# A change to a kernel

A Trainium2 kernel in Tile for eight cores. Each change is traced through the code before it is run; then its result is given, and at the end why.

## The inputs

From the reference program:

~~~python
kernel_name = 'mk_sandwich_d1_jaxref_r4_061a62'
~~~

The reference program's inputs, by name, type and shape, before any split over the cores:

~~~text
L0_attn_hidden_states: bfloat16 [2, 1024, 512]
L0_attn_w_qkv: bfloat16 [512, 1536]
L0_attn_b_qkv: bfloat16 [1536]
L0_attn_w_proj: bfloat16 [512, 512]
L0_attn_b_proj: bfloat16 [512]
L0_ffn_gate_w: bfloat16 [8, 512]
L0_ffn_w1: bfloat16 [8, 352, 512]
L0_ffn_w2: bfloat16 [8, 512, 352]
L0_ffn_w3: bfloat16 [8, 352, 512]
L0_ffn_sw1: bfloat16 [352, 512]
L0_ffn_sw2: bfloat16 [512, 352]
L0_ffn_sw3: bfloat16 [352, 512]
L0_ffn_expert_bias: bfloat16 [8]
~~~

## The kernel

This version passes the check below.

~~~python
import numpy as np
import concourse.bass as bass
from concourse import mybir
BF = mybir.dt.bfloat16
F32 = mybir.dt.float32
ACTF = mybir.ActivationFunctionType
ALU = mybir.AluOpType
G8 = [list(range(8))]
NH = 16
def input_shard_spec():
    s8 = ("core_a", "core_b", "hbm")
    return {
        "L0_ffn_w1": (s8, None, None),
        "L0_ffn_w2": (s8, None, None),
        "L0_ffn_w3": (s8, None, None),
        "L0_ffn_sw1": (s8, None),
        "L0_ffn_sw2": (s8, None),
        "L0_ffn_sw3": (s8, None),
    }
def _bf_pieces(v):
    import ml_dtypes
    v = v.astype(np.float32)
    out = []
    for _ in range(3):
        p = v.astype(ml_dtypes.bfloat16)
        out.append(p)
        v = v - p.astype(np.float32)
    return out
def _alibi_tables():
    import ml_dtypes
    S = 1024
    ka = np.zeros((4, 128, S), ml_dtypes.bfloat16)
    qa = np.zeros((4, 128, S), ml_dtypes.bfloat16)
    start = 2.0 ** (-0.5)
    for g in range(4):
        for i in range(4):
            slope = np.float64(np.float32(start * start ** (4 * g + i)))
            v = np.float32(32.0 * slope * np.arange(S))
            vq = np.float32(32.0 * slope * (np.arange(S) + 64))
            for j, (p, pq) in enumerate(zip(_bf_pieces(v), _bf_pieces(vq))):
                r0 = (32, 0, 96, 64)[i] + j
                ka[g, r0] = p
                qa[g, r0] = 1.0
                ka[g, r0 + 3] = 1.0
                qa[g, r0 + 3] = -pq
    return ka, qa
def kernel(tc, ins, outs):
    import ml_dtypes
    nc = tc.nc
    x = ins["L0_attn_hidden_states"]
    out = outs[0]
    ka_np, qa_np = _alibi_tables()
    kqa_d = nc.inline_tensor(np.ascontiguousarray(np.stack([ka_np, qa_np], axis=2)), name="alibi_kq")
    mk = np.zeros((128, 132), np.float32)
    mk[:, 0:128] = np.eye(128)
    mk[:, 128] = (np.arange(128) // 32) % 2 == 0
    mk[:, 129] = 1 - mk[:, 128]
    mk[:, 130] = mk[:, 129]
    mk[:, 131] = mk[:, 128]
    cst_d = nc.inline_tensor(mk.astype(ml_dtypes.bfloat16), name="consts")
    from contextlib import ExitStack
    with ExitStack() as st:
        cp = st.enter_context(tc.sbuf_pool(name="const", bufs=1))
        pp = st.enter_context(tc.psum_pool(name="ps", bufs=2))
        fst = ExitStack()
        fp = fst.enter_context(tc.sbuf_pool(name="front", bufs=1))
        wp = fst.enter_context(tc.sbuf_pool(name="work", bufs=2))
        pid = nc.partition_id()
        b = pid // 4
        g = pid % 4
        xt = fp.tile([128, 8, 512], BF, name="xt")
        xf = x[:, :, :].rearrange("b s d -> (b s) d")
        def load_x(t0, n):
            nc.sync.dma_start(out=xt[:, t0:t0 + n, :],
                              in_=xf[bass.ds(b * 1024 + 128 * t0, 128 * n), :].rearrange("(t p) d -> p t d", p=128))
        w1n = fp.tile([128, 3, 512], BF, name="w1n")
        w3n = fp.tile([128, 3, 512], BF, name="w3n")
        def load_w(wn, nm, eng):
            eng.dma_start(out=wn[:, 0:2, :], in_=ins[nm][0, 0:256, :].rearrange("(r p) d -> p r d", p=128))
            eng.dma_start(out=wn[0:96, 2, :], in_=ins[nm][0, 256:352, :])
        cst = cp.tile([128, 132], BF, name="cst")
        nc.scalar.dma_start(out=cst[:], in_=cst_d[:, :])
        ident = cst[:, 0:128]
        load_w(w1n, "L0_ffn_w1", nc.scalar)
        warm = cp.tile([128, 8], F32, name="warm")
        load_x(0, 2)
        load_x(2, 2)
        bqk = cp.tile([128, 2, 1], BF, name="bqk")
        bv = ins["L0_attn_b_qkv"][:].rearrange("(j c o) -> j c o", j=3, o=1)
        for j in range(2):
            nc.gpsimd.dma_start(out=bqk[:, j, :], in_=bv[j, bass.ds(g * 128, 128), :])
        bvb = fp.tile([128, 128], BF, name="bvb")
        nc.gpsimd.dma_start(out=bvb[:], in_=bv[2, bass.ds(g * 128, 128), :].rearrange("c o -> o c").to_broadcast([128, 128]))
        wq = fp.tile([128, 4, 3, 128], BF, name="wq")
        wqv = ins["L0_attn_w_qkv"][:, :].rearrange("(k p) (j c) -> p k j c", p=128, j=3)
        for j in range(3):
            nc.sync.dma_start(out=wq[:, :, j, :], in_=wqv[:, :, j, bass.ds(g * 128, 128)])
        kqaug = fp.tile([128, 2, 1024], BF, name="kqaug")
        nc.sync.dma_start(out=kqaug[:], in_=kqa_d[:, :, :, :].rearrange("g p j s -> (g p) j s")[bass.ds(g * 128, 128), :, :])
        load_x(4, 2)
        load_x(6, 2)
        load_w(w3n, "L0_ffn_w3", nc.sync)
        s13n = fp.tile([44, 2, 512], BF, name="s13n")
        nc.sync.dma_start(out=s13n[:, 0, :], in_=ins["L0_ffn_sw1"][:, :])
        nc.sync.dma_start(out=s13n[:, 1, :], in_=ins["L0_ffn_sw3"][:, :])
        w2n = fp.tile([128, 4, 352], BF, name="w2n")
        nc.sync.dma_start(out=w2n[:], in_=ins["L0_ffn_w2"][0, :, :].rearrange("(r p) h -> p r h", p=128))
        s2n = fp.tile([64, 352], BF, name="s2n")
        nc.sync.dma_start(out=s2n[:], in_=ins["L0_ffn_sw2"][:, :])
        gn = cp.tile([8, 512], BF, name="gn")
        nc.sync.dma_start(out=gn[:], in_=ins["L0_ffn_gate_w"][:, :])
        wpj = cp.tile([128, 4, 512], BF, name="wpj")
        nc.sync.dma_start(out=wpj[:], in_=ins["L0_attn_w_proj"][:, :].rearrange("(k p) c -> p k c", p=128))
        bpj = cp.tile([128, 512], BF, name="bpj")
        ebias = cp.tile([128, 8], BF, name="ebias")
        nc.sync.dma_start(out=ebias[:], in_=ins["L0_ffn_expert_bias"][:].rearrange("(o c) -> o c", o=1).to_broadcast([128, 8]))
        xo = cp.tile([128, 2, 512], BF, name="xo")
        nc.sync.dma_start(out=xo[:], in_=x[:, bass.ds(pid * 128, 128), :].rearrange("b p d -> p b d"))
        mhalf = cp.tile([128, 8], F32, name="mhalf")
        nc.gpsimd.memset(mhalf[:], -0.5)
        nc.gpsimd.memset(bpj[:], 0.0)
        nc.sync.dma_start(out=bpj[0:1, :], in_=ins["L0_attn_b_proj"][:].rearrange("(o c) -> o c", o=1))
        V1 = fp.tile([128, 8, 4, 33], BF, name="V1")
        my2 = cp.tile([128, 3, 576], BF, name="my2")
        nc.gpsimd.memset(my2[:, 2, :], 0.0)
        row0 = cp.tile([128, 128], BF, name="row0")
        nc.gpsimd.memset(row0[:], 0.0)
        nc.gpsimd.memset(row0[0:1, :], 1.0)
        msk = fp.tile([128, 4], F32, name="msk")
        zz = fp.tile([128, 512], BF, name="zz")
        nc.vector.memset(zz[:], 0.0)
        nc.vector.memset(warm[:], 0.0)
        nc.vector.memset(V1[:, :, :, 32:33], 1.0)
        nc.scalar.activation(warm[:, 0:1], warm[:, 1:2], ACTF.Exp)
        nc.gpsimd.tensor_copy(msk[:], cst[:, 128:132])
        def stats(src, mv):
            s6 = wp.tile([128, 6], F32, name="bn6", tag="bn6", bufs=3)
            nc.vector.bn_stats(s6[:], src)
            nc.vector.bn_aggr(mv, s6[:])
        def rstd(out_, var, n):
            ve = wp.tile([128, 2], F32, name="ve", bufs=4)
            nc.vector.tensor_scalar(ve[:, 0:n], var, 1e-5, None, ALU.add)
            nc.gpsimd.tensor_tensor(out_, ve[:, 0:n], mhalf[:, 0:n], ALU.pow)
        xT = fp.tile([128, 4, 1024], BF, name="xT")
        qkT = fp.tile([128, 2, 2, 1024], BF, name="qkT")
        bxy = cp.tile([128, 2, 2], F32, name="bxy")
        aug = fp.tile([128, 2, 2, 1024], BF, name="aug")
        mvs = [fp.tile([128, 2, 2], F32, name=f"mv1_{c}") for c in range(4)]
        rs = [fp.tile([128, 2], F32, name=f"r1_{c}") for c in range(4)]
        xns = [fp.tile([128, 2, 512], BF, name=f"xn{c}") for c in range(4)]
        pqs = [None] * 4
        def f_stats(c):
            for i in range(2):
                stats(xt[:, 2 * c + i, :], mvs[c][:, i, :])
            rstd(rs[c][:], mvs[c][:, :, 1:2].rearrange("p a o -> p (a o)"), 2)
        def f_norm(c):
            for i in range(2):
                nc.vector.tensor_scalar(xns[c][:, i, :], xt[:, 2 * c + i, :], mvs[c][:, i, 0:1], rs[c][:, i:i + 1], ALU.subtract, ALU.mult)
        def f_tr(c):
            tg = dict(tag="big", bufs=3) if c < 2 else dict(tag="ms", bufs=1)
            pt = pp.tile([128, 2, 4, 128], BF, name="ptx", **tg)
            for i in range(2):
                for k in range(4):
                    nc.tensor.transpose(pt[:, i, k, :], xns[c][:, i, 128 * k:128 * k + 128], ident)
            dst = xT[:, :, 256 * c:256 * c + 256].rearrange("p k (i q) -> p i k q", i=2)
            if c == 1:
                nc.scalar.copy(dst, pt[:])
            else:
                nc.vector.tensor_copy(dst, pt[:])
        def f_proj(c, parts=(0, 1, 2)):
            cs = slice(256 * c, 256 * c + 256)
            if parts[0] == 0:
                pqs[c] = pp.tile([128, 4, 256], F32, name="pq", tag="big", bufs=3)
            pq = pqs[c]
            for j in parts:
                if j < 2:
                    for k in range(4):
                        nc.tensor.matmul(pq[:, j, :], wq[:, k, j, :], xT[:, k, cs], start=(k == 0), stop=(k == 3))
                else:
                    for i in range(2):
                        t = 2 * c + i
                        for k in range(4):
                            nc.tensor.matmul(pq[:, 2, 128 * i:128 * i + 128], xT[:, k, 128 * t:128 * t + 128], wq[:, k, 2, :],
                                             start=(k == 0), stop=(k == 3))
        def f_bias():
            for j in range(2):
                nc.gpsimd.tensor_scalar(bxy[:, j, :], msk[:, 0:2], bqk[:, j, :], None, ALU.mult)
        def f_aug(c0, c1):
            gs = slice(256 * c0, 256 * c1)
            for w in range(2):
                nc.scalar.activation(aug[:, 0, w, gs], kqaug[:, 1, gs], ACTF.Identity, scale=msk[:, 2 + w:3 + w], bias=bxy[:, 0, w:w + 1])
                nc.gpsimd.tensor_scalar(aug[:, 1, w, gs], kqaug[:, 0, gs], msk[:, 2 + w:3 + w], bxy[:, 1, w:w + 1], ALU.mult, ALU.add)
        def f_evac(c):
            cs = slice(256 * c, 256 * c + 256)
            pq = pqs[c]
            for w in range(2):
                for j in range(2):
                    nc.vector.scalar_tensor_tensor(qkT[:, j, w, cs], pq[:, j, :], msk[:, w:w + 1], aug[:, j, w, cs], ALU.mult, ALU.add)
            nc.vector.tensor_tensor(V1[:, 2 * c:2 * c + 2, :, 0:32],
                                    pq[:, 2, :].rearrange("p (t h d) -> p t h d", t=2, h=4),
                                    bvb[:].rearrange("p (o h d) -> p o h d", o=1, h=4).to_broadcast([128, 2, 4, 32]), ALU.add)
        attnT = cp.tile([128, 8, 128], BF, name="attnT")
        steps = [(c, kb) for c in range(4) for kb in range(2 * c + 2)]
        PTs, pvts, pvbs = {}, {}, {}
        def filler(n):
            c, kb = steps[n]
            if kb > 0:
                nc.tensor.matmul(pvbs[c][:, 264:456], zz[:, 0:128], zz[:, 0:192], start=False, stop=True, skip_group_check=True)
        def a_qk(n):
            c, kb = steps[n]
            off = max(0, kb - 2 * c) * 128
            PT = wp.tile([128, 4, 256], BF, name="PT", bufs=4)
            PTs[n] = PT
            sc = pp.tile([128, 4, 256], F32, name="sc", tag="big", bufs=3)
            ks = slice(128 * kb, 128 * kb + 128)
            qs = slice(256 * c + off, 256 * c + 256)
            for w in range(2):
                for rg in range(2):
                    hs = slice(64 * rg, 64 * rg + 64)
                    nc.tensor.matmul(sc[:, 2 * rg + w, off:], qkT[hs, 1, w, ks], qkT[hs, 0, w, qs], start=True, stop=True,
                                     tile_position=(64 * rg, 0), skip_group_check=True)
            nc.scalar.activation(PT[:, :, off:], sc[:, :, off:], ACTF.Exp, scale=1.0 / 32)
            if kb >= 2 * c:
                nc.gpsimd.affine_select(PT[:, :, off:off + 128], PT[:, :, off:off + 128], pattern=[[0, 4], [1, 128]],
                                        compare_op=ALU.is_ge, fill=0.0, base=0, channel_multiplier=-1)
        def a_pv(n):
            c, kb = steps[n]
            off = max(0, kb - 2 * c) * 128
            PT = PTs.pop(n)
            if kb == 0:
                pvbs[c] = pp.tile([128, 512], F32, name="pvt", tag="pv", bufs=1)
                pvts[c] = pvbs[c][:, 0:264].rearrange("p (j h d) -> p j h d", j=2, h=4)
            pvt = pvts[c]
            for j in range(off // 128, 2):
                for h in range(4):
                    nc.tensor.matmul(pvt[:, j, h, :], PT[:, h, 128 * j:128 * j + 128], V1[:, kb, h, :],
                                     start=(kb == 0 and j == 0 and h == 0), stop=(kb == 2 * c + j), skip_group_check=True)
        ans = {}
        def a_norm(c):
            pvt = pvts[c]
            rc = wp.tile([128, 2, 4, 1], F32, name="rc")
            nc.vector.reciprocal(rc[:], pvt[:, :, :, 32:33])
            an = wp.tile([128, 2, 4, 32], BF, name="an")
            ans[c] = an
            nc.vector.tensor_tensor(an[:], pvt[:, :, :, 0:32], rc[:].to_broadcast([128, 2, 4, 32]), ALU.mult)
        def a_out(c):
            pt = pp.tile([128, 2, 128], BF, name="pta", tag="ms", bufs=1)
            for j in range(2):
                nc.tensor.transpose(pt[:, j, :], ans[c][:, j, :, :].rearrange("p h d -> p (h d)"), ident)
            nc.vector.tensor_copy(attnT[:, 2 * c:2 * c + 2, :], pt[:])
        my13 = cp.tile([128, 4, 792], BF, name="my13")
        def weights13(a):
            wn = (w1n, w3n)[a]
            pt = pp.tile([128, 2, 4, 128], BF, name="ptw", tag="big", bufs=3)
            for r in range(2):
                for k in range(4):
                    nc.tensor.transpose(pt[:, r, k, :], wn[:, r, 128 * k:128 * k + 128], ident)
            nc.scalar.copy(my13[:, :, 352 * a:352 * a + 256].rearrange("p k (r c) -> p r k c", r=2), pt[:])
        def weights13b():
            pt = pp.tile([128, 2, 4, 128], BF, name="ptw2", tag="big", bufs=3)
            for a, wn in enumerate((w1n, w3n)):
                for k in range(4):
                    nc.tensor.transpose(pt[:, a, k, 0:96], wn[0:96, 2, 128 * k:128 * k + 128], ident[0:96, 0:96])
            nc.scalar.copy(my13[:, :, 0:704].rearrange("p k (a c) -> p a k c", a=2)[:, :, :, 256:352], pt[:, :, :, 0:96])
            pt = pp.tile([128, 2, 4, 44], BF, name="ptw3", tag="ms", bufs=1)
            for a in range(2):
                for k in range(4):
                    nc.tensor.transpose(pt[:, a, k, :], s13n[:, a, 128 * k:128 * k + 128], ident[0:44, 0:44])
            nc.scalar.copy(my13[:, :, 704:792].rearrange("p k (a c) -> p a k c", a=2), pt[:])
        def weights2(d):
            pt = pp.tile([128, 3, 128], BF, name="pt2", tag="ms", bufs=1)
            w = 128 if d < 4 else 64
            for h in range(3):
                n = 128 if h < 2 else 96
                src = w2n[:, d, 128 * h:128 * h + n] if d < 4 else s2n[:, 128 * h:128 * h + n]
                nc.tensor.transpose(pt[0:n, h, 0:w], src, ident[0:w, 0:w])
            nc.vector.tensor_copy(my2[:, 0:2, 128 * d:128 * d + w], pt[:, 0:2, 0:w])
            nc.vector.tensor_copy(my2[0:96, 2, 128 * d:128 * d + w], pt[0:96, 2, 0:w])
        all13 = [cp.tile([128, 8, 2 * 792], BF, name=f"all13_{i}") for i in range(2)]
        all2 = cp.tile([128, 8, 3 * 576], BF, name="all2")
        def gather(dst, src, stream):
            with tc.collective(replica_groups=G8, shared_outs=[dst], sems=1, stream=stream) as cc:
                (recv,) = cc.sems
                inc = cc.remote_dma_broadcast_einops(dst, src, remote_sem=recv, repeat="R p f -> S p R f")
                cc.wait_inc(recv, inc, acquire=[dst])
        W13 = [a[:].rearrange("p e (k c) -> p e k c", k=2) for a in all13]
        W2 = all2[:].rearrange("p e (k c) -> p e k c", k=3)
        gT = cp.tile([128, 4, 8], BF, name="gT")
        ET = mybir.EngineType
        with tc.manual_schedule(engines={ET.PE, ET.DVE, ET.Activation, ET.Pool}):
            def warmup(n, w=512):
                pw = pp.tile([128, 512], F32, name="pw", tag="ms", bufs=1)
                for _ in range(n):
                    nc.tensor.matmul(pw[:, 0:w], zz[:, 0:128], zz[:, 0:w], start=True, stop=True, skip_group_check=True)
            warmup(8)
            weights13(0)
            f_stats(0)
            f_stats(1)
            warmup(9)
            f_norm(0)
            f_tr(0)
            f_bias()
            f_norm(1)
            warmup(1)
            f_proj(0)
            f_aug(0, 1)
            f_tr(1)
            f_aug(1, 2)
            f_stats(2)
            f_evac(0)
            f_stats(3)
            f_proj(1)
            a_qk(0)
            a_qk(1)
            f_evac(1)
            with tc.collective(replica_groups=G8, shared_outs=[all13[0][:], all13[1][:]], sems=2) as cc:
                weights13(1)
                weights13b()
                f_norm(2)
                a_qk(2)
                a_qk(3)
                f_tr(2)
                f_norm(3)
                f_aug(2, 4)
                a_pv(0)
                a_pv(1)
                for i, (dst, src) in enumerate(((all13[0], my13[:, 0:2, :]), (all13[1], my13[:, 2:4, :]))):
                    inc = cc.remote_dma_broadcast_einops(dst[:], src.rearrange("p a c -> p (a c)"), remote_sem=cc.sems[i], repeat="R p f -> S p R f")
                    cc.wait_inc(cc.sems[i], inc, acquire=[dst[:]])
                a_norm(0)
                f_proj(2)
                f_tr(3)
                f_evac(2)
                for n in range(4, 20):
                    a_qk(n)
                    if n == 5:
                        f_proj(3)
                        f_evac(3)
                    if n >= 5:
                        filler(n - 3)
                        a_pv(n - 3)
                    if n == 7:
                        a_out(0)
                    if n - 3 in (5, 11):
                        a_norm(1 if n - 3 == 5 else 2)
                    if n - 4 in (5, 11):
                        a_out(1 if n - 4 == 5 else 2)
                    if 11 <= n < 16:
                        weights2(n - 11)
            a_pv(17)
            a_pv(18)
            a_pv(19)
            a_norm(3)
            a_out(3)
            recvT = cp.tile([128, 8, 128], BF, name="recvT")
            with tc.collective(replica_groups=G8, shared_outs=[recvT[:]], sems=1, stream="attn") as cc:
                (recv,) = cc.sems
                inc = cc.remote_dma_broadcast_einops(recvT[:], attnT[:], remote_sem=recv, rearrange="R p (S s) c -> S p (R s) c", sizes={"s": 1})
                cc.wait_inc(recv, inc, acquire=[recvT[:]])
            gather(all2[:], my2[:].rearrange("p a c -> p (a c)"), "w2")
        fst.close()
        cp = st.enter_context(tc.sbuf_pool(name="back", bufs=1))
        wp = st.enter_context(tc.sbuf_pool(name="work2", bufs=2))
        pt = pp.tile([128, 4, 8], BF, name="ptg", tag="ms", bufs=1)
        for k in range(4):
            nc.tensor.transpose(pt[:, k, :], gn[:, 128 * k:128 * k + 128], ident[0:8, 0:8])
        nc.vector.tensor_copy(gT[:], pt[:])
        def ln_stats(src):
            mv = wp.tile([128, 2], F32, name="mvx", bufs=4)
            stats(src, mv[:])
            r = wp.tile([128, 1], F32, name="rx", bufs=4)
            rstd(r[:], mv[:, 1:2], 1)
            return mv, r
        x2 = cp.tile([128, 2, 512], BF, name="x2")
        fin = cp.tile([128, 2, 8, 512], BF, name="fin")
        for t in range(2):
            py = pp.tile([128, 512], F32, name="py", tag="ms", bufs=1)
            nc.tensor.matmul(py[:], row0[:], bpj[:], start=True, stop=False)
            for k in range(4):
                nc.tensor.matmul(py[:], recvT[:, 4 * t + k, :], wpj[:, k, :], start=False, stop=(k == 3))
            mv, r = ln_stats(py[:])
            x1 = wp.tile([128, 512], F32, name="x1")
            nc.vector.tensor_scalar(x1[:], py[:], mv[:, 0:1], r[:], ALU.subtract, ALU.mult)
            nc.vector.tensor_tensor(x1[:], x1[:], xo[:, t, :], ALU.add)
            mv, r = ln_stats(x1[:])
            hf = wp.tile([128, 512], F32, name="hf")
            nc.vector.tensor_scalar(hf[:], x1[:], mv[:, 0:1], r[:], ALU.subtract, ALU.mult)
            hh = wp.tile([128, 2, 512], BF, name="hh")
            nc.vector.tensor_copy(hh[:, 0, :], hf[:])
            nc.vector.tensor_tensor(hh[:, 1, :], hf[:], hh[:, 0, :], ALU.subtract)
            hT = wp.tile([128, 8, 128], BF, name="hT")
            pt = pp.tile([128, 8, 128], BF, name="pth", tag="ms", bufs=1)
            for k in range(8):
                nc.tensor.transpose(pt[:, k, :], hh[:, k // 4, 128 * (k % 4):128 * (k % 4) + 128], ident)
            nc.vector.tensor_copy(hT[:], pt[:])
            pl = pp.tile([128, 8], F32, name="pl", tag="ms", bufs=1)
            for k in range(8):
                nc.tensor.matmul(pl[:], hT[:, k, :], gT[:, k % 4, :], start=(k == 0), stop=(k == 7))
            sg = wp.tile([128, 8], F32, name="sg")
            nc.scalar.activation(sg[:], pl[:], ACTF.Tanh, scale=0.5)
            nc.vector.tensor_scalar(sg[:], sg[:], 0.5, 0.5, ALU.mult, ALU.add)
            sb = wp.tile([128, 8], F32, name="sb")
            nc.vector.tensor_tensor(sb[:], sg[:], ebias[:], ALU.add)
            m8 = wp.tile([128, 8], F32, name="m8")
            nc.vector.max(m8[:], sb[:])
            coef = wp.tile([128, 8], F32, name="coef")
            nc.vector.scalar_tensor_tensor(coef[:], sb[:], m8[:, 1:2], sg[:], ALU.is_ge, ALU.mult)
            po = pp.tile([128, 512], F32, name="po", tag="pv", bufs=1)
            for e in range(9):
                pab = pp.tile([128, 2, 512], F32, name="pab", tag="big", bufs=3)
                for a in range(2):
                    for k in range(4):
                        if e < 8:
                            rhs = W13[k // 2][:, e, k % 2, 352 * a:352 * a + 352]
                        else:
                            rhs = W13[k // 2][:, :, k % 2, 704 + 44 * a:704 + 44 * a + 44]
                        nc.tensor.matmul(pab[:, a, 0:352], hT[:, k, :], rhs, start=(k == 0), stop=(k == 3))
                si = wp.tile([128, 352], BF, name="si")
                hd = wp.tile([128, 352], BF, name="hd")
                if e < 8:
                    nc.scalar.activation(si[:], pab[:, 0, 0:352], ACTF.Silu, scale=coef[:, e:e + 1])
                    nc.vector.scalar_tensor_tensor(hd[:], pab[:, 1, 0:352], coef[:, e:e + 1], si[:], ALU.mult, ALU.mult)
                else:
                    nc.scalar.activation(si[:], pab[:, 0, 0:352], ACTF.Silu)
                    nc.vector.tensor_tensor(hd[:], pab[:, 1, 0:352], si[:], ALU.mult)
                pt = pp.tile([128, 3, 128], BF, name="pthd", tag="ms", bufs=1)
                for m in range(3):
                    n = 128 if m < 2 else 96
                    nc.tensor.transpose(pt[0:n, m, :], hd[:, 128 * m:128 * m + n], ident)
                hdT = wp.tile([128, 3, 128], BF, name="hdT")
                nc.vector.tensor_copy(hdT[:, 0:2, :], pt[:, 0:2, :])
                nc.vector.tensor_copy(hdT[0:96, 2, :], pt[0:96, 2, :])
                for m in range(3):
                    n = 128 if m < 2 else 96
                    rhs = W2[0:n, e, m, 0:512] if e < 8 else W2[0:n, :, m, 512:576]
                    nc.tensor.matmul(po[:], hdT[0:n, m, :], rhs, start=(e == 0 and m == 0), stop=(e == 8 and m == 2))
            mv, r = ln_stats(po[:])
            xf2 = wp.tile([128, 512], F32, name="xf2")
            nc.vector.tensor_scalar(xf2[:], po[:], mv[:, 0:1], r[:], ALU.subtract, ALU.mult)
            nc.vector.tensor_tensor(x2[:, t, :], xf2[:], x1[:], ALU.add)
            gather(fin[:, t, :, :], x2[:, t, :], None)
            nc.sync.dma_start(out=out[t, :, :].rearrange("(s p) d -> p s d", p=128), in_=fin[:, t, :, :])
~~~

## The check

Each version is built for the chip and then run in the instruction-level simulator with its race detector on. The run must end, and the outputs must be finite and agree with the reference within bounds. A version can fail by a data race, a semaphore race, a deadlock, NaN or inf, wrong values, a read of memory that it has not written, or a refusal by the build. The simulator fills memory that was never written with NaN and refuses most reads of bytes that still belong to an earlier tile. Tile gives a tile its slot at its first write; tiles of one tag take their slots in the order in which the code first writes them, while other ready work may be reordered; a deadlock over slots is found when the kernel is built. The race detector takes semaphore waits and drains, with what follows from them, as order. Queue order serves between TensorE's matmuls and transposes, except in the row-tile case below; on another engine it does not order a compute instruction's write after an earlier compute instruction's read, whatever the distance. It also counts as data races, when nothing orders them, two engines on one PSUM bank and 32-partition quadrant, reads included; two matmuls from different row tiles of one tiling mode into one bank and quadrant; and two Pool instructions in which different Q7 cores both read or both write the same 16 partitions, the cores being counted from each operand's start partition. A wait on an engine's compute instruction covers its earlier compute instructions. Most reads of SBUF or PSUM bytes last written under another tensor's name are refused, padding included.

## Change 1, to the kernel above

~~~diff
--- before.py
+++ after.py
@@ -3,6 +3,7 @@
 from concourse import mybir
 BF = mybir.dt.bfloat16
 F32 = mybir.dt.float32
+I32 = mybir.dt.int32
 ACTF = mybir.ActivationFunctionType
 ALU = mybir.AluOpType
 G8 = [list(range(8))]
@@ -61,8 +62,8 @@
     from contextlib import ExitStack
     with ExitStack() as st:
         cp = st.enter_context(tc.sbuf_pool(name="const", bufs=1))
-        pp = st.enter_context(tc.psum_pool(name="ps", bufs=2))
         fst = ExitStack()
+        pp = fst.enter_context(tc.psum_pool(name="ps", bufs=2))
         fp = fst.enter_context(tc.sbuf_pool(name="front", bufs=1))
         wp = fst.enter_context(tc.sbuf_pool(name="work", bufs=2))
         pid = nc.partition_id()
@@ -126,6 +127,12 @@
         row0 = cp.tile([128, 128], BF, name="row0")
         nc.gpsimd.memset(row0[:], 0.0)
         nc.gpsimd.memset(row0[0:1, :], 1.0)
+        iotab = cp.tile([128, 256], BF, name="iotab")
+        iota8 = cp.tile([128, 8], F32, name="iota8")
+        iota5 = cp.tile([128, 512], F32, name="iota5")
+        ones = cp.tile([128, 128], BF, name="ones")
+        ltri = cp.tile([128, 128], BF, name="ltri")
+        sis = [cp.tile([128, 3, 256], BF, name=f"si{i}") for i in range(3)]
         msk = fp.tile([128, 4], F32, name="msk")
         zz = fp.tile([128, 512], BF, name="zz")
         nc.vector.memset(zz[:], 0.0)
@@ -347,10 +354,23 @@
                         a_out(1 if n - 4 == 5 else 2)
                     if 11 <= n < 16:
                         weights2(n - 11)
+                    if n == 16:
+                        pg = pp.tile([128, 4, 8], BF, name="ptg", tag="ms", bufs=1)
+                        for k in range(4):
+                            nc.tensor.transpose(pg[:, k, :], gn[:, 128 * k:128 * k + 128], ident[0:8, 0:8])
+                        nc.vector.tensor_copy(gT[:], pg[:])
+            nc.gpsimd.iota(iota5[:], [[1, 512]], base=0, channel_multiplier=0, allow_small_or_imprecise_dtypes=True)
+            nc.gpsimd.iota(iota8[:], [[1, 8]], base=0, channel_multiplier=0, allow_small_or_imprecise_dtypes=True)
+            nc.gpsimd.iota(iotab[:], [[1, 256]], base=0, channel_multiplier=0, allow_small_or_imprecise_dtypes=True)
+            nc.gpsimd.memset(ones[:], 1.0)
+            nc.gpsimd.affine_select(ltri[:], ones[:], pattern=[[1, 128]], compare_op=ALU.is_gt, fill=0.0, base=0, channel_multiplier=-1)
             a_pv(17)
             a_pv(18)
             a_pv(19)
             a_norm(3)
+            nc.scalar.activation(warm[:, 0:1], warm[:, 1:2], ACTF.Silu)
+            for i in range(3):
+                nc.vector.memset(sis[i][:], 0.0)
             a_out(3)
             recvT = cp.tile([128, 8, 128], BF, name="recvT")
             with tc.collective(replica_groups=G8, shared_outs=[recvT[:]], sems=1, stream="attn") as cc:
@@ -361,82 +381,243 @@
         fst.close()
         cp = st.enter_context(tc.sbuf_pool(name="back", bufs=1))
         wp = st.enter_context(tc.sbuf_pool(name="work2", bufs=2))
-        pt = pp.tile([128, 4, 8], BF, name="ptg", tag="ms", bufs=1)
-        for k in range(4):
-            nc.tensor.transpose(pt[:, k, :], gn[:, 128 * k:128 * k + 128], ident[0:8, 0:8])
-        nc.vector.tensor_copy(gT[:], pt[:])
-        def ln_stats(src):
-            mv = wp.tile([128, 2], F32, name="mvx", bufs=4)
-            stats(src, mv[:])
-            r = wp.tile([128, 1], F32, name="rx", bufs=4)
-            rstd(r[:], mv[:, 1:2], 1)
-            return mv, r
+        pp = st.enter_context(tc.psum_pool(name="ps2", bufs=1))
+        banks = [pp.tile([128, 512], F32, name=f"bank{i}") for i in range(6)]
+        turn = [0]
+        def bank(shape, dt=F32):
+            v = banks[turn[0] % 6][:]
+            turn[0] += 1
+            n = int(np.prod(shape[1:]))
+            v = v.bitcast(dt)[:, 0:n] if dt != F32 else v[:, 0:n]
+            if len(shape) == 3:
+                v = v.rearrange("p (a b) -> p a b", a=shape[1])
+            return v
+        nm = lambda m: 128 if m < 2 else 96
+        x1 = cp.tile([128, 2, 512], F32, name="x1")
+        hf = cp.tile([128, 2, 512], F32, name="hf")
+        hh = cp.tile([128, 2, 2, 512], BF, name="hh")
+        hT = cp.tile([128, 2, 8, 128], BF, name="hT")
         x2 = cp.tile([128, 2, 512], BF, name="x2")
         fin = cp.tile([128, 2, 8, 512], BF, name="fin")
-        for t in range(2):
-            py = pp.tile([128, 512], F32, name="py", tag="ms", bufs=1)
-            nc.tensor.matmul(py[:], row0[:], bpj[:], start=True, stop=False)
-            for k in range(4):
-                nc.tensor.matmul(py[:], recvT[:, 4 * t + k, :], wpj[:, k, :], start=False, stop=(k == 3))
-            mv, r = ln_stats(py[:])
-            x1 = wp.tile([128, 512], F32, name="x1")
-            nc.vector.tensor_scalar(x1[:], py[:], mv[:, 0:1], r[:], ALU.subtract, ALU.mult)
-            nc.vector.tensor_tensor(x1[:], x1[:], xo[:, t, :], ALU.add)
-            mv, r = ln_stats(x1[:])
-            hf = wp.tile([128, 512], F32, name="hf")
-            nc.vector.tensor_scalar(hf[:], x1[:], mv[:, 0:1], r[:], ALU.subtract, ALU.mult)
-            hh = wp.tile([128, 2, 512], BF, name="hh")
-            nc.vector.tensor_copy(hh[:, 0, :], hf[:])
-            nc.vector.tensor_tensor(hh[:, 1, :], hf[:], hh[:, 0, :], ALU.subtract)
-            hT = wp.tile([128, 8, 128], BF, name="hT")
-            pt = pp.tile([128, 8, 128], BF, name="pth", tag="ms", bufs=1)
-            for k in range(8):
-                nc.tensor.transpose(pt[:, k, :], hh[:, k // 4, 128 * (k % 4):128 * (k % 4) + 128], ident)
-            nc.vector.tensor_copy(hT[:], pt[:])
-            pl = pp.tile([128, 8], F32, name="pl", tag="ms", bufs=1)
-            for k in range(8):
-                nc.tensor.matmul(pl[:], hT[:, k, :], gT[:, k % 4, :], start=(k == 0), stop=(k == 7))
-            sg = wp.tile([128, 8], F32, name="sg")
-            nc.scalar.activation(sg[:], pl[:], ACTF.Tanh, scale=0.5)
-            nc.vector.tensor_scalar(sg[:], sg[:], 0.5, 0.5, ALU.mult, ALU.add)
-            sb = wp.tile([128, 8], F32, name="sb")
-            nc.vector.tensor_tensor(sb[:], sg[:], ebias[:], ALU.add)
-            m8 = wp.tile([128, 8], F32, name="m8")
-            nc.vector.max(m8[:], sb[:])
-            coef = wp.tile([128, 8], F32, name="coef")
-            nc.vector.scalar_tensor_tensor(coef[:], sb[:], m8[:, 1:2], sg[:], ALU.is_ge, ALU.mult)
-            po = pp.tile([128, 512], F32, name="po", tag="pv", bufs=1)
-            for e in range(9):
-                pab = pp.tile([128, 2, 512], F32, name="pab", tag="big", bufs=3)
-                for a in range(2):
+        Pt = cp.tile([128, 2, 8, 256], BF, name="Pt")
+        STt = cp.tile([128, 2, 512], BF, name="STt")
+        stmp = cp.tile([128, 512], BF, name="stmp")
+        Sb = cp.tile([128, 4, 256], BF, name="Sb")
+        ybT = cp.tile([128, 4, 768], BF, name="ybT")
+        ysb = cp.tile([128, 4, 512], BF, name="ysb")
+        def ln2(srcs, tag):
+            mv = cp.tile([128, 2, 2], F32, name="mv" + tag)
+            r = cp.tile([128, 2], F32, name="r" + tag)
+            for t in range(2):
+                stats(srcs[t], mv[:, t, :])
+            rstd(r[:], mv[:, :, 1:2].rearrange("p a o -> p (a o)"), 2)
+            return mv, r
+        with tc.manual_schedule(engines={ET.PE, ET.DVE, ET.Activation, ET.Pool}):
+            hfz = cp.tile([128, 512], F32, name="hfz")
+            nc.gpsimd.memset(hfz[:], 0.0)
+            po = pp.tile([128, 2, 512], F32, name="po", tag="po", bufs=1)
+            for i in range(6):
+                if i % 2 == 0:
+                    nc.vector.memset(banks[i][:], 0.0)
+                else:
+                    nc.scalar.activation(banks[i][:], hfz[:], ACTF.Copy)
+            pys = []
+            for t in range(2):
+                py = bank([128, 512])
+                nc.tensor.matmul(py, row0[:], bpj[:], start=True, stop=False)
+                for k in range(4):
+                    nc.tensor.matmul(py, recvT[:, 4 * t + k, :], wpj[:, k, :], start=False, stop=(k == 3))
+                pys.append(py)
+            mv1, r1 = ln2(pys, "a")
+            for t in range(2):
+                nc.vector.scalar_tensor_tensor(x1[:, t, :], pys[t], r1[:, t:t + 1], xo[:, t, :], ALU.mult, ALU.add)
+            mv2, r2 = ln2([x1[:, t, :] for t in range(2)], "b")
+            nb2 = cp.tile([128, 2], F32, name="nb2")
+            nc.vector.scalar_tensor_tensor(nb2[:], mv2[:, :, 0:1].rearrange("p a o -> p (a o)"), -1.0, r2[:], ALU.mult, ALU.mult)
+            for t in range(2):
+                nc.scalar.activation(hh[:, t, 0, :], x1[:, t, :], ACTF.Identity, scale=r2[:, t:t + 1], bias=nb2[:, t:t + 1])
+                nc.vector.tensor_scalar(hf[:, t, :], x1[:, t, :], r2[:, t:t + 1], nb2[:, t:t + 1], ALU.mult, ALU.add)
+            for t in range(2):
+                nc.vector.tensor_tensor(hh[:, t, 1, :], hf[:, t, :], hh[:, t, 0, :], ALU.subtract)
+            for w in range(2):
+                for t in range(2):
+                    pt = bank([128, 4, 128], BF)
                     for k in range(4):
-                        if e < 8:
-                            rhs = W13[k // 2][:, e, k % 2, 352 * a:352 * a + 352]
-                        else:
-                            rhs = W13[k // 2][:, :, k % 2, 704 + 44 * a:704 + 44 * a + 44]
-                        nc.tensor.matmul(pab[:, a, 0:352], hT[:, k, :], rhs, start=(k == 0), stop=(k == 3))
-                si = wp.tile([128, 352], BF, name="si")
-                hd = wp.tile([128, 352], BF, name="hd")
-                if e < 8:
-                    nc.scalar.activation(si[:], pab[:, 0, 0:352], ACTF.Silu, scale=coef[:, e:e + 1])
-                    nc.vector.scalar_tensor_tensor(hd[:], pab[:, 1, 0:352], coef[:, e:e + 1], si[:], ALU.mult, ALU.mult)
-                else:
-                    nc.scalar.activation(si[:], pab[:, 0, 0:352], ACTF.Silu)
-                    nc.vector.tensor_tensor(hd[:], pab[:, 1, 0:352], si[:], ALU.mult)
-                pt = pp.tile([128, 3, 128], BF, name="pthd", tag="ms", bufs=1)
+                        nc.tensor.transpose(pt[:, k, :], hh[:, t, w, 128 * k:128 * k + 128], ident)
+                    if w == 0:
+                        nc.scalar.copy(hT[:, t, 0:4, :], pt)
+                    else:
+                        nc.vector.tensor_copy(hT[:, t, 4:8, :], pt)
+            pl = bank([128, 2, 8])
+            for t in range(2):
+                for k in range(8):
+                    nc.tensor.matmul(pl[:, t, :], hT[:, t, k, :], gT[:, k % 4, :], start=(k == 0), stop=(k == 7))
+            th = cp.tile([128, 2, 8], F32, name="th")
+            nc.scalar.activation(th[:], pl, ACTF.Tanh, scale=0.5)
+            hds = []
+            for t in range(2):
+                pa = bank([128, 352])
+                pb = bank([128, 352])
+                for a, p_ in enumerate((pa, pb)):
+                    for k in range(4):
+                        nc.tensor.matmul(p_, hT[:, t, k, :], W13[k // 2][:, :, k % 2, 704 + 44 * a:704 + 44 * a + 44], start=(k == 0), stop=(k == 3))
+                hds.append((pa, pb))
+            sg = cp.tile([128, 2, 8], F32, name="sg")
+            nc.vector.tensor_scalar(sg[:], th[:], 0.5, 0.5, ALU.mult, ALU.add)
+            sb = cp.tile([128, 2, 8], F32, name="sb")
+            nc.vector.tensor_tensor(sb[:], sg[:], ebias[:].rearrange("p (o e) -> p o e", o=1).to_broadcast([128, 2, 8]), ALU.add)
+            m8 = cp.tile([128, 2, 8], F32, name="m8")
+            ix = cp.tile([128, 2, 8], mybir.dt.uint32, name="ix")
+            for t in range(2):
+                nc.vector.max(m8[:, t, :], sb[:, t, :])
+            for t in range(2):
+                nc.vector.max_index(ix[:, t, :], m8[:, t, :], sb[:, t, :])
+            ixf = cp.tile([128, 2, 2, 1], F32, name="ixf")
+            nc.vector.tensor_copy(ixf[:], ix[:, :, 0:2].rearrange("p t (j o) -> p t j o", o=1))
+            io8 = iota8[:].rearrange("p (a b e) -> p a b e", a=1, b=1).to_broadcast([128, 2, 2, 8])
+            e12 = cp.tile([128, 2, 2, 8], F32, name="e12")
+            nc.vector.tensor_tensor(e12[:], io8, ixf[:].to_broadcast([128, 2, 2, 8]), ALU.is_equal)
+            g12 = cp.tile([128, 2, 2, 8], F32, name="g12")
+            nc.vector.tensor_tensor(g12[:], io8, ixf[:].to_broadcast([128, 2, 2, 8]), ALU.is_gt)
+            selc = cp.tile([128, 2, 16], BF, name="selc")
+            nc.vector.tensor_tensor(selc[:, :, 0:8], e12[:, :, 0, :], e12[:, :, 1, :], ALU.add)
+            nc.vector.tensor_tensor(selc[:, :, 8:16], g12[:, :, 0, :], g12[:, :, 1, :], ALU.add)
+            coef = cp.tile([128, 2, 8], F32, name="coef")
+            nc.vector.tensor_tensor(coef[:], selc[:, :, 0:8], sg[:], ALU.mult)
+            pr = bank([128, 32])
+            nc.tensor.matmul(pr[:, 0:8], ltri[:], selc[:, 0, 0:8], start=True, stop=True, skip_group_check=True)
+            nc.tensor.matmul(pr[:, 8:16], ltri[:], selc[:, 1, 0:8], start=True, stop=False, skip_group_check=True)
+            nc.tensor.matmul(pr[:, 8:16], ones[:], selc[:, 0, 0:8], start=False, stop=True, skip_group_check=True)
+            nc.tensor.matmul(pr[:, 16:32], ones[:], selc[:, 0, :], start=True, stop=False, skip_group_check=True)
+            nc.tensor.matmul(pr[:, 16:32], ones[:], selc[:, 1, :], start=False, stop=True, skip_group_check=True)
+            rk = cp.tile([128, 4, 8], F32, name="rk")
+            nc.vector.tensor_copy(rk[:], pr.rearrange("p (a e) -> p a e", a=4))
+            ci = cp.tile([1, 2, 8], I32, name="ci")
+            nc.vector.tensor_scalar(ci[:, 0, :], rk[0:1, 2, :], 1.0, None, ALU.max)
+            nc.vector.tensor_copy(ci[:, 1, :], rk[0:1, 3, :])
+            for e in range(8):
+                nc.vector.tensor_scalar(Pt[:, 0, e, :], iotab[:], rk[:, 0, e:e + 1], coef[:, 0, e:e + 1], ALU.is_equal, ALU.mult)
+                eng = nc.vector if e < 3 else nc.gpsimd
+                eng.tensor_scalar(Pt[:, 1, e, :], iotab[:], rk[:, 1, e:e + 1], coef[:, 1, e:e + 1], ALU.is_equal, ALU.mult)
+            _, wid = nc.values_load_multi_w_load_instructions(ci[0:1, 0, :], engines=(ET.PE, ET.Activation, ET.DVE), min_val=1, max_val=256,
+                                                              skip_runtime_bounds_check_because="an expert's count on a core is clamped to at least 1 and is at most its 256 tokens")
+            _, offs = nc.values_load_multi_w_load_instructions(ci[0:1, 1, :], engines=(ET.Activation,), min_val=0, max_val=512,
+                                                               skip_runtime_bounds_check_because="offsets are prefix sums of counts that total 512")
+            shT = []
+            for t in range(2):
+                pa, pb = hds[t]
+                si = wp.tile([128, 352], BF, name="ssi")
+                nc.scalar.activation(si[:], pa, ACTF.Silu)
+                hd = wp.tile([128, 352], BF, name="shd")
+                nc.vector.tensor_tensor(hd[:], pb, si[:], ALU.mult)
+                pt = bank([128, 3, 128], BF)
                 for m in range(3):
-                    n = 128 if m < 2 else 96
-                    nc.tensor.transpose(pt[0:n, m, :], hd[:, 128 * m:128 * m + n], ident)
-                hdT = wp.tile([128, 3, 128], BF, name="hdT")
+                    nc.tensor.transpose(pt[0:nm(m), m, :], hd[:, 128 * m:128 * m + nm(m)], ident)
+                hdT = cp.tile([128, 3, 128], BF, name=f"shT{t}")
                 nc.vector.tensor_copy(hdT[:, 0:2, :], pt[:, 0:2, :])
                 nc.vector.tensor_copy(hdT[0:96, 2, :], pt[0:96, 2, :])
+                shT.append(hdT)
+            def shared2(t):
                 for m in range(3):
-                    n = 128 if m < 2 else 96
-                    rhs = W2[0:n, e, m, 0:512] if e < 8 else W2[0:n, :, m, 512:576]
-                    nc.tensor.matmul(po[:], hdT[0:n, m, :], rhs, start=(e == 0 and m == 0), stop=(e == 8 and m == 2))
-            mv, r = ln_stats(po[:])
-            xf2 = wp.tile([128, 512], F32, name="xf2")
-            nc.vector.tensor_scalar(xf2[:], po[:], mv[:, 0:1], r[:], ALU.subtract, ALU.mult)
-            nc.vector.tensor_tensor(x2[:, t, :], xf2[:], x1[:], ALU.add)
-            gather(fin[:, t, :, :], x2[:, t, :], None)
+                    nc.tensor.matmul(po[:, t, :], shT[t][0:nm(m), m, :], W2[0:nm(m), :, m, 512:576], start=(m == 0), stop=False, skip_group_check=True)
+            xgs, hids = {}, {}
+            psr = [nc.tensor.shape_register(i) for i in range(8)]
+            asr = [nc.scalar.shape_register(i) for i in range(2)]
+            vsr = [nc.vector.shape_register(i) for i in range(2)]
+            def gather_e(e):
+                nc.tensor.move_shape([psr[0]], [[(1, wid[e])]])
+                nc.scalar.move_shape([asr[0]], [[(256, 2), (1, wid[e])]])
+                nc.vector.move_shape([vsr[0]], [[(256, 2), (1, wid[e])]])
+                xg = wp.tile([128, 4, 256], BF, name="xg", bufs=3)
+                xgs[e] = xg
+                for kk in range(2):
+                    pg = bank([128, 2, 256])
+                    for k in (2 * kk, 2 * kk + 1):
+                        for t in range(2):
+                            nc.tensor.matmul(pg[:, k % 2, :].shape_from_register(psr[0]), hh[:, t, 0, 128 * k:128 * k + 128],
+                                             Pt[:, t, e, :].shape_from_register(psr[0]), start=(t == 0), stop=(t == 1), skip_group_check=True)
+                    o_, i_ = xg[:, 2 * kk:2 * kk + 2, :], pg
+                    if kk == 0:
+                        nc.scalar.activation(o_.shape_from_register(asr[0]), i_.shape_from_register(asr[0]), ACTF.Copy)
+                    else:
+                        nc.vector.tensor_copy(o_.shape_from_register(vsr[0]), i_.shape_from_register(vsr[0]))
+            def ffn1(e):
+                xg = xgs.pop(e)
+                nc.tensor.move_shape([psr[1]], [[(1, wid[e])]])
+                nc.scalar.move_shape([asr[1]], [[(1, wid[e])]])
+                hid = wp.tile([128, 3, 256], BF, name="hid", bufs=3)
+                hids[e] = hid
+                si = sis[e % 3]
+                for m in range(3):
+                    n = 128
+                    pf = bank([128, 2, 256])
+                    for a in range(2):
+                        for k in range(4):
+                            nc.tensor.matmul(pf[0:n, a, :].shape_from_register(psr[1]), W13[k // 2][:, e, k % 2, 352 * a + 128 * m:352 * a + 128 * m + n],
+                                             xg[:, k, :].shape_from_register(psr[1]), start=(k == 0), stop=(k == 3), skip_group_check=True)
+                    nc.scalar.activation(si[0:n, m, :].shape_from_register(asr[1]), pf[0:n, 0, :].shape_from_register(asr[1]), ACTF.Silu)
+                    nc.vector.tensor_tensor(hid[0:n, m, :], pf[0:n, 1, :], si[0:n, m, :], ALU.mult)
+            def ffn2(e):
+                hid = hids.pop(e)
+                nc.tensor.move_shape([psr[2]], [[(1, wid[e])]])
+                for dd in range(2):
+                    pz = bank([128, 2, 256])
+                    for d in (2 * dd, 2 * dd + 1):
+                        for m in range(3):
+                            n = 128
+                            nc.tensor.matmul(pz[:, d % 2, :].shape_from_register(psr[2]), W2[0:n, e, m, 128 * d:128 * d + 128],
+                                             hid[0:n, m, :].shape_from_register(psr[2]), start=(m == 0), stop=(m == 2), skip_group_check=True)
+                    nc.scalar.copy(ybT[:, 2 * dd:2 * dd + 2, bass.ds(offs[e], 256)], pz)
+            gather_e(0)
+            gather_e(1)
+            slot = cp.tile([128, 2, 1, 8], F32, name="slot")
+            nc.vector.tensor_tensor(slot[:].rearrange("p t o e -> p t (o e)"), rk[:, 0:2, :], rk[:, 3:4, :].to_broadcast([128, 2, 8]), ALU.add)
+            nc.vector.tensor_tensor(e12[:], e12[:], slot[:].to_broadcast([128, 2, 2, 8]), ALU.mult)
+            s12 = cp.tile([128, 2, 2], F32, name="s12")
+            nc.vector.tensor_reduce(s12[:], e12[:], mybir.AxisListType.X, ALU.add)
+            for e in range(8):
+                ffn1(e)
+                if e == 1:
+                    shared2(0)
+                    shared2(1)
+                if e >= 1:
+                    ffn2(e - 1)
+                if e + 2 < 8:
+                    gather_e(e + 2)
+                if e == 3:
+                    for t in range(2):
+                        nc.gpsimd.tensor_scalar(STt[:, t, :], iota5[:], s12[:, t, 0:1], None, ALU.is_equal)
+                        nc.gpsimd.tensor_scalar(stmp[:], iota5[:], s12[:, t, 1:2], None, ALU.is_equal)
+                        nc.gpsimd.tensor_tensor(STt[:, t, :], STt[:, t, :], stmp[:], ALU.add)
+            pt = bank([128, 4, 256], BF)
+            for t in range(2):
+                for j in range(4):
+                    nc.tensor.transpose(pt[:, j, 128 * t:128 * t + 128], STt[:, t, 128 * j:128 * j + 128], ident)
+            nc.vector.tensor_copy(Sb[:], pt)
+            ffn2(7)
+            for j in range(4):
+                pt = bank([128, 4, 128], BF)
+                for k in range(4):
+                    nc.tensor.transpose(pt[:, k, :], ybT[:, k, 128 * j:128 * j + 128], ident)
+                if j % 2 == 0:
+                    nc.vector.tensor_copy(ysb[:, j, :], pt.rearrange("p k c -> p (k c)"))
+                else:
+                    nc.scalar.copy(ysb[:, j, :], pt.rearrange("p k c -> p (k c)"))
+            for t in range(2):
+                for j in range(4):
+                    nc.tensor.matmul(po[:, t, :], Sb[:, j, 128 * t:128 * t + 128], ysb[:, j, :], start=False, stop=(j == 3), skip_group_check=True)
+            m1r = cp.tile([128, 2], F32, name="m1r")
+            nc.vector.tensor_tensor(m1r[:], mv1[:, :, 0:1].rearrange("p a o -> p (a o)"), r1[:], ALU.mult)
+            for t in range(2):
+                mv4 = cp.tile([128, 2], F32, name=f"mv4{t}")
+                r4 = cp.tile([128, 1], F32, name=f"r4{t}")
+                nb4 = cp.tile([128, 1], F32, name=f"nb4{t}")
+                stats(po[:, t, :], mv4[:])
+                rstd(r4[:], mv4[:, 1:2], 1)
+                nc.vector.tensor_scalar(nb4[:], mv4[:, 0:1], r4[:], m1r[:, t:t + 1], ALU.mult, ALU.add)
+                xs = wp.tile([128, 512], F32, name="xs")
+                nc.vector.scalar_tensor_tensor(xs[:], po[:, t, :], r4[:], x1[:, t, :], ALU.mult, ALU.add)
+                nc.vector.tensor_scalar(x2[:, t, :], xs[:], nb4[:], None, ALU.subtract)
+                gather(fin[:, t, :, :], x2[:, t, :], None)
+        for t in range(2):
             nc.sync.dma_start(out=out[t, :, :].rearrange("(s p) d -> p s d", p=128), in_=fin[:, t, :, :])
~~~

### Trace

1. The hunks in order.
 - `I32` is added.
 - `pp` moves into `fst`, ahead of `fp` and `wp`, so `fst.close()` now frees PSUM.
 - New const tiles are `iotab`, `iota8`, `iota5`, `ones`, `ltri` and three `sis`.
 - At `n == 16` the gate transpose `ptg` (tag `ms`) writes `gT`. Pool fills the iotas and masks; ACT runs a dummy `Silu`; DVE clears `sis`.
 - The back end becomes a routed mixture. It has a pool `ps2` with six `bank` tiles and `po`, ranks by matmul with `ltri`/`ones`, one-hot `Pt`, counts `wid` and offsets `offs` in registers, `gather_e`/`ffn1`/`ffn2`, a scatter through `Sb`, and a final norm. Both x2 gathers sit inside a second `manual_schedule`; the output DMAs come after it.

2. PSUM space. The front uses `big` 3×2 banks, `ms` 1 and `pv` 1, which is 8. The back uses six banks of 512 fp32 (2 KiB each) and `po` [2,512] of two banks, again 8. The two never coexist, since `pp` closes with `fst`. SBUF growth is small beside a front that frees about 60 KiB.

3. Does `ptg` at n=16 block tag `ms`? `weights2` runs for n=11..15 and `a_out(2)` at n=15. Then `ptg` is written and emptied by a DVE copy, and `a_out(3)` comes last. Program order per engine matches slot order, so no cycle forms.

4. Are all new const names written before reading? `iota5`, `iota8`, `iotab` and `ones` are written by Pool; `ltri` by `affine_select` from `ones`; `sis` by DVE memset. The condition j − p > 0 makes `ltri[p,j]` 1 for p < j, so the product gives an exclusive rank. The bf16 values 0..255 are exact.

5. Bank rotation. py takes 0 and 1; the hh transposes 2,3,4,5; `pl` 0; pa/pb 1,2 and 3,4; `pr` 5; the shared transposes 0 and 1; gather 0 takes 2,3; gather 1 takes 4,5; `ffn1(0)` takes 0,1,2. All are views of the same six tiles, so each reuse meets its earlier readers through tile tracking, and no slot is requested again. A cycle would need a backward dependence, and every dependence runs forward in the code.

6. Is there a bank conflict in `ffn1`? ACT reads `pf[0:n, 0, :]` and DVE reads `pf[0:n, 1, :]` of one bank. The DVE line takes `si[0:n, m, :]`, which that ACT instruction writes, so it waits. In `gather_e`, kk=0 goes to ACT and kk=1 to DVE, each with its own bank. In the opening clears, even banks go to DVE and odd ones to ACT.

7. Accumulation bits. The PSUM page of the Trainium skill says `first_mm` clears the whole bank's bits in the quadrants written. In `pr`, columns 8:16 start and finish before 16:32 start, and 0:8 is a single matmul. In `pl`, `pg`, `pf` and `pz` each group ends before the next starts. `po[:, t, :]` is a bank per t: `shared2` starts it with m=0, and the later `start=False` matmuls find the bits set because nothing else touches those banks.

8. Does the padding past `wid` give NaN or unwritten reads? Take wid=70. `pg` columns 0..69 are written, `xg` is copied with `(256, 2), (1, wid)`, and `ffn1` reads only 70 columns of it. `hid[0:n, m, :]` multiplies all 256 columns: `pf` columns 70..255 hold older bank contents, and `si` holds zeros or an earlier expert's values (e−3 or e−6). Every bank was cleared in full under its own name, so nothing is unwritten. Could bf16 transposes read as fp32 be NaN? The high half of each word is a finite bf16, whose exponent is not all ones, so the word is finite. The product is finite, and `ffn2` reads only 70 columns of `hid`.

9. The third block uses n=128 instead of 96. W13 columns 352·a+256 to 352·a+384 end at 736 at most, below 792. Rows 96..127 of `hid` then hold foreign products, but `W2` rows 96..127 of m=2 are zero: `my2[:, 2, :]` is memset and only rows 0:96 are filled afterwards. Finite times zero adds nothing.

10. Offsets. `g12` counts selected indices below e, so `pr` 24:32 is an exclusive prefix. `ffn2` writes 256 columns from `offs[e]`; the largest end is 512+256 = 768, the size of `ybT`. Padding from expert e is overwritten by expert e+1, in ACT queue order. An expert with no tokens (wid 1) writes a column that a later expert rewrites, or one at 512 or beyond that nobody reads. All 512 slots end up right.

11. Routing values. `Pt` is (iota == rank)·coef, and coef is zero for unselected tokens, so the gathered column is coef·h. Before, `Silu(coef·a)` times coef·b was used; a linear layer on coef·h gives the same. `m8` columns 0 and 1 name the top two, as the old `is_ge` did. `STt` has ones at slot = rank + offset; its transposes give `Sb` as slots by tokens, which matches the rows of `ysb`.

12. Norm algebra. `x1` omits −mean·rstd, a per-row constant. The second norm ignores it, and `nb4 = mean4·r4 + m1r` removes it from x2. This agrees with the old formula.

13. Engine legality. Pool touches only SBUF (`Pt`, `STt`, `hfz`, iotas). DVE instructions take one PSUM tensor each: `pys` with `xo`, `pb` with `si`, `po` with `x1`. PSUM writes by ACT and DVE are fp32. All two-input instructions start at partition 0. Whether `move_shape` waits for instructions already issued under the same register, the Trainium skill does not say; the code uses a separate register per purpose and issues moves and users on one engine.

14. Same-engine reuse. `stmp` is rewritten by Pool for t=1 after the t=0 add reads it; tile tracking records that write-after-read. `xg` and `hid` have three buffers: gather 3 reuses gather 0's slot, whose last reader `ffn1(0)` is already issued.

15. The gathers under manual scheduling. t=0's broadcast precedes t=1's `rstd` on Pool, but every core runs the same order and no core's send needs its own later work. The `acquire=[dst]` wait still orders the output DMA after arrival.

16. Weighing. No certain fault was found. The riskiest new access is the full-width read `pf[0:n, 1, :]` beyond `wid`; the whole-bank clears and `nc.vector.memset(sis[i][:], 0.0)` close it. What remains is the register-shape machinery, whose tracking the printed lines do not show. The forecast is a pass.

Verdict before the run: it passes the check (chance of passing: 75 in 100).

### Result

The version passed the check.

## Why change 1 passed

A near version read memory that it had not written, or went out of bounds:

~~~text
concourse.bass_interp.WorkerFailure: Worker process crashed during simulation: 1 (exit code 1), 2 (exit code 1), 3 (exit code 1), 4 (exit code 1), 5 (exit code 1), 6 (exit code 1), 7 (exit code 1), 8 (exit code 1)
Worker 1 raised RuntimeError: Attempt to read data for psum tensor bk_1166 (id: 69) accessed memory that's potentially conflicting with
- sc_789 (line 221, id: 48)
(The other workers' errors are in this exception's `raised`, and on stderr.)
~~~

From that version to this one (the hunks that bear on the fault; 7 others are left out):

~~~diff
--- before.py
+++ after.py
@@ -383,6 +383,14 @@
         wp = st.enter_context(tc.sbuf_pool(name="work2", bufs=2))
         pp = st.enter_context(tc.psum_pool(name="ps2", bufs=1))
-        def bank(shape, dt=F32, name="bk"):
-            return pp.tile(shape, dt, name=name, tag="w", bufs=6)
+        banks = [pp.tile([128, 512], F32, name=f"bank{i}") for i in range(6)]
+        turn = [0]
+        def bank(shape, dt=F32):
+            v = banks[turn[0] % 6][:]
+            turn[0] += 1
+            n = int(np.prod(shape[1:]))
+            v = v.bitcast(dt)[:, 0:n] if dt != F32 else v[:, 0:n]
+            if len(shape) == 3:
+                v = v.rearrange("p (a b) -> p a b", a=shape[1])
+            return v
         nm = lambda m: 128 if m < 2 else 96
         x1 = cp.tile([128, 2, 512], F32, name="x1")
@@ -406,15 +414,22 @@
             return mv, r
         with tc.manual_schedule(engines={ET.PE, ET.DVE, ET.Activation, ET.Pool}):
+            hfz = cp.tile([128, 512], F32, name="hfz")
+            nc.gpsimd.memset(hfz[:], 0.0)
             po = pp.tile([128, 2, 512], F32, name="po", tag="po", bufs=1)
+            for i in range(6):
+                if i % 2 == 0:
+                    nc.vector.memset(banks[i][:], 0.0)
+                else:
+                    nc.scalar.activation(banks[i][:], hfz[:], ACTF.Copy)
             pys = []
             for t in range(2):
                 py = bank([128, 512])
-                nc.tensor.matmul(py[:], row0[:], bpj[:], start=True, stop=False)
+                nc.tensor.matmul(py, row0[:], bpj[:], start=True, stop=False)
                 for k in range(4):
-                    nc.tensor.matmul(py[:], recvT[:, 4 * t + k, :], wpj[:, k, :], start=False, stop=(k == 3))
+                    nc.tensor.matmul(py, recvT[:, 4 * t + k, :], wpj[:, k, :], start=False, stop=(k == 3))
                 pys.append(py)
-            mv1, r1 = ln2([p[:] for p in pys], "a")
-            for t in range(2):
-                nc.vector.scalar_tensor_tensor(x1[:, t, :], pys[t][:], r1[:, t:t + 1], xo[:, t, :], ALU.mult, ALU.add)
+            mv1, r1 = ln2(pys, "a")
+            for t in range(2):
+                nc.vector.scalar_tensor_tensor(x1[:, t, :], pys[t], r1[:, t:t + 1], xo[:, t, :], ALU.mult, ALU.add)
             mv2, r2 = ln2([x1[:, t, :] for t in range(2)], "b")
             nb2 = cp.tile([128, 2], F32, name="nb2")
@@ -553,5 +568,5 @@
                             nc.tensor.matmul(pz[:, d % 2, :].shape_from_register(psr[2]), W2[0:n, e, m, 128 * d:128 * d + 128],
                                              hid[0:n, m, :].shape_from_register(psr[2]), start=(m == 0), stop=(m == 2), skip_group_check=True)
-                    nc.scalar.copy(ybT[:, 2 * dd:2 * dd + 2, bass.ds(offs[e], 256)], pz[:])
+                    nc.scalar.copy(ybT[:, 2 * dd:2 * dd + 2, bass.ds(offs[e], 256)], pz)
             gather_e(0)
             gather_e(1)
@@ -579,5 +594,5 @@
                 for j in range(4):
                     nc.tensor.transpose(pt[:, j, 128 * t:128 * t + 128], STt[:, t, 128 * j:128 * j + 128], ident)
-            nc.vector.tensor_copy(Sb[:], pt[:])
+            nc.vector.tensor_copy(Sb[:], pt)
             ffn2(7)
             for j in range(4):
~~~

The easiest place to break is the full-width work on partly written banks. `gather_e`, `ffn1` and `ffn2` write only `wid[e]` columns through `shape_from_register`, yet `nc.vector.tensor_tensor(hid[0:n, m, :], pf[0:n, 1, :], si[0:n, m, :], ALU.mult)` reads all 256, and `nc.scalar.copy(ybT[...], pz)` reads all of `pz`.

In the near version `bank` returned `pp.tile(shape, dt, name=name, tag="w", bufs=6)`, a new tile each call. Columns past `wid[e]` then still belonged to whichever earlier tensor wrote those bytes. The message says so: a read of `bk_1166` met bytes of `sc_789`, the attention score tile of the earlier PSUM pool `ps`. The rule, that such a read is refused, padding included, comes from the check's text. Which read of `bk_1166` failed is not printed; likely a full-width one.

Here `bank` gives views of six lasting tiles, `banks[turn[0] % 6][:]`, so every later write carries the same name, and the loop with `nc.vector.memset(banks[i][:], 0.0)` and `nc.scalar.activation(banks[i][:], hfz[:], ACTF.Copy)` writes all six in full before the first use. The bytes past the count are then old finite values under the right name. Only `wid[e]` columns of `hid` go on to `ffn2`, and surplus columns of `ybT` are overwritten by the next expert or lie at 512 and beyond.

The trace in hindsight. Step 8 decided it: the banks "cleared in full under its own name". It covers `pf`; `pz` has the same full-width read, and step 10 follows only where its surplus columns land. Step 2's "SBUF growth is small" is wrong, though its "about 60 KiB" is fair for `front`: `xt`, `xT`, `xns` and `kqaug` take 28 KiB per partition, `qkT` and `aug` 16, `wq`, `w1n`, `w3n`, `s13n`, `w2n` and `s2n` 14.4, `V1`, `zz` and `bvb` 3.3, before small tiles and `work`: about 62 KiB in `front` alone, near 71 with `work` (`PT` 8, `rc` and `an` about 1), while the back's tiles grow from about 42 to about 78 KiB and the const tiles by 7.5, about 43 in all, which is not small; the build shows that it still fits. Step 13 left the tracking of shape registers open; the pass shows it holds in the simulator, not on a chip.

To carry over. When register-sized writes are followed by full-width reads, check that the bytes past the count were written under the same tensor's name, not merely that they are finite.
